# A change to a kernel

A Trainium2 kernel in raw Bass. Each change is traced through the code before it is run; then its result is given, and at the end why.

## The inputs

From the reference program:

~~~python
kernel_name = 'mk_vit_tower_postln_d1_tok_img256_r4_0df8c8'
~~~

The reference program's inputs, by name, type and shape:

~~~text
x: float32 [64, 64, 64, 3]
L0_tok_fc0_w: float32 [3, 32]
L0_tok_fc0_b: float32 [32]
L0_tok_sw0: float32 [32, 32, 20, 20]
L0_tok_cw0: float32 [32, 32]
L0_tok_cb0: float32 [32]
L0_tok_sw1: float32 [32, 32, 20, 20]
L0_tok_cw1: float32 [32, 32]
L0_tok_cb1: float32 [32]
L0_tok_sw2: float32 [32, 32, 20, 20]
L0_tok_cw2: float32 [32, 32]
L0_tok_cb2: float32 [32]
L0_tok_sw3: float32 [32, 32, 20, 20]
L0_tok_cw3: float32 [32, 32]
L0_tok_cb3: float32 [32]
L0_tok_fc1_w: float32 [32, 64]
L0_tok_fc1_b: float32 [64]
L0_tok_fc2_w: float32 [64, 1]
L0_tok_fc2_b: float32 [1]
L0_attn_A_log: float32 [64, 16]
L0_attn_D_skip: float32 [64]
L0_attn_W_B: float32 [16, 64]
L0_attn_W_C: float32 [16, 64]
L0_attn_W_delta: float32 [64, 64]
L0_attn_b_delta: float32 [64]
L0_attn_W_in: float32 [128, 64]
L0_attn_b_in: float32 [128]
L0_attn_W_out: float32 [64, 64]
L0_attn_b_out: float32 [64]
L0_attn_conv_w: float32 [64, 1, 3]
L0_attn_conv_b: float32 [64]
L0_ffn_W1: float32 [64, 256]
L0_ffn_b1: float32 [256]
L0_ffn_Wg: float32 [256, 8]
L0_ffn_bg: float32 [8]
L0_ffn_Wd: float32 [8, 256, 64]
L0_ffn_bd: float32 [8, 64]
~~~

## The kernel

This version passes the check below. Parts that the changes do not touch are left out, as marked.

~~~python
from contextlib import ExitStack
import numpy as np
import concourse.bass as bass
from concourse import mybir
F32 = mybir.dt.float32
ALU = mybir.AluOpType
ACT = mybir.ActivationFunctionType
AX = mybir.AxisListType
IMAGES, SIDE, CH, KEPT = 64, 64, 32, 20
PAIRS = IMAGES // 2
QUADS = IMAGES // 4
KXI = KEPT // 4
MODES = KXI * KEPT
TOK = IMAGES * SIDE
HALF = TOK // 2
NSTATE, HID, EXPERTS, EPS = 16, 256, 8, 1e-5
FLT_MAX = float(np.finfo(np.float32).max)
F0_COLS = 32 + 20 + 128 + 32 + 32 + 2
LAST = 3
def pixel(grp, bank, i, par):
    return 16 * grp + 4 * bank + i if par == 0 else 16 * bank + 4 * grp + i
def build_kernel(nc, t, out):
    with ExitStack() as ctx:
        def sb(name, cols, rows=128):
# ... lines 25 to 31 left out
        w_blk = sb("px_buf", MODES * 128)
        z_buf = sb("z_buf", 2 * SIDE * CH)
        h_w = sb("h_w", 2 * 2 * CH * KEPT)
        yt_buf = sb("yt", 2 * 1024)
        t_in = sb("t_in", 2 * KXI * 128)
# ... lines 37 to 39 left out
        conv_w = sb("conv_w", 4 * CH)
        layer_b = sb("layer_b", 4)
        fc1 = sb("fc1", 64)
        fc1_b = sb("fc1_b", 1)
        fc2 = sb("fc2", 8 * 32)
        h_bias = sb("h_bias", 1)
        marks = sb("marks", 8)
        h_t = sb("h_t", TOK)
        ps_p = ps("ps_p", 2048)
        ps_q = ps("ps_q", 2048)
        ps_d, ps_e, ps_g, ps_t = ps_p[:, 0:1024], ps_p[:, 1024:2048], ps_q[:, 0:1024], ps_q[:, 1024:2048]
        BANK = [t_[:, 512 * h:512 * h + 512] for t_ in (ps_d, ps_e, ps_g, ps_t) for h in range(2)]
# ... lines 52 to 65 stand in the diff
            "pe_bc", "unit_done", "bu_done", "decay_ready", "scan_done", "y_added", "y_ready", "pe_out",
            "out_t_ready", "pe_rows", "norm_done", "pe_nt", "nt_ready", "pe_hid", "hid_ready", "pe_gate",
# ... lines 68 to 72 left out
        ident = tabs[:, 0:128]
        f_h2, f_w2, g_w2, g_h2 = tabs[:, 128:168], tabs[:, 168:248], tabs[:, 248:376], tabs[:, 376:440]
        block_ones = tabs[:, 440:568]
        fc0_rep, lift_mask = f0[:, 0:32], f0[:, 32:52]
        fc0_t, cw0_t, cw0_b = f0[0:32, 52:180], f0[0:32, 180:212], f0[0:32, 212:244]
# ... lines 78 to 88 stand in the diff
        h_modes = h_t[:, 0:PAIRS * 120]
        w_modes, lift = h_w[:, 0:1280], h_w[:, 1280:1920]
        xt_dram = nc.dram_tensor("xt_scratch", (PAIRS * 128, 2048), F32, kind="Internal").ap()
        xt_dram = xt_dram.rearrange("(p q) n -> q p n", q=128)
        xr_dram = nc.dram_tensor("xr_scratch", (PAIRS * 2 * 96, 128), F32, kind="Internal").ap()
        xr_rows = xr_dram.rearrange("(p r) c -> r p c", r=96)
        xr_px = xr_dram.rearrange("(p a w k) c -> a k p w c", a=4, w=16, k=3)
# ... lines 96 to 98 left out
        def mm(pe, *a, **k):
            return pe.matmul(*a, skip_group_check=True, **k)
        def first(i):
            return isinstance(i, int) and i == 0
        def reached(eng, name, value):
            if not (isinstance(value, int) and value <= 0):
                eng.wait_ge(s[name], value)
        def settle(pe):
            pe.sem_inc(s["pe_waited"], 1)
# ... lines 108 to 201 left out
        MIX = [(g, k, 4 * (g % 2) + k) for g in range(5) for k in range(4)]
        MIX += [(g, 4, (4 + g) % 8) for g in range(5)]
        NMIX = len(MIX)
        MIX_DVE, MIX_ACT = (NMIX + 1) // 2, NMIX // 2
        def load_weights(sp, l):
            if l >= 1:
                sp.wait_ge(s["pe_c"], NMIX * l)
            for j in range(4):
                sp.dma_start(w_raw[32 * j:32 * j + 32, :].rearrange("p (o m) -> p o m", o=CH),
                             t[f"sw{l}"][:, :, j * MODES:(j + 1) * MODES]).then_inc(s["raw_in"], 16)
# ... lines 212 to 219 stand in the diff
                units = MIX[at:at + 4] if at < 20 else MIX[at:at + 1]
                for n in range(at, at + len(units)):
                    reuse = [m for m in range(n) if MIX[m][2] == MIX[n][2]]
                    if reuse:
                        m = reuse[-1]
                        pe.wait_ge(s["c_act"] if m % 2 else s["c_dve"],
# ... lines 226 to 236 left out
        def mix_out(l, p):
            eng = nc.vector if p == 0 else nc.scalar
            for n in range(p, NMIX, 2):
                g, k, bank = MIX[n]
                eng.wait_ge(s["pe_c"], NMIX * l + n + 1)
                src, dst = BANK[bank], modes[:, 2560 * k + 512 * g:2560 * k + 512 * g + 512]
                if n == 0:
                    nc.vector.tensor_scalar(dst[:, 0:64], src[:, 0:64], layer_b[:, l:l + 1], None, ALU.add)
                    src, dst = src[:, 64:], dst[:, 64:]
                if p == 0:
# ... lines 247 to 358 stand in the diff
                    for to in range(4):
                        for b in range(2):
# ... lines 361 to 602 stand in the diff
        u_pad = view(modes, 0, 32 * XROW)
        u_c, gate_z = view(modes, 2112), view(modes, 4160)
        v_t, e_t, l_t = view(modes, 6208), view(modes, 8256), view(modes, 10304)
        du, delta, decay = view(w_blk, 0), view(w_blk, 2048), view(w_blk, 4096)
        scan_in, hc, y_t = view(w_blk, 6144), view(w_blk, 8192), view(w_blk, 10240)
        scan_h = z_buf[:, 0:2048]
        rows, dev, sq, normed, normed_t = (view(modes, a) for a in (0, 2112, 4160, 6208, 8256))
# ... lines 610 to 612 left out
        at = [0]
# ... lines 614 to 774 left out
        def tail_dve(dve):
            V = nc.vector
            steps = [0]
            def then(ins):
                steps[0] += 1
                ins.then_inc(s["dve_step"], 1)
# ... lines 781 to 787 stand in the diff
            V.memset(u3[:, :, XROW - 1:XROW], 0.0)
            d3 = decay.rearrange("p (b l) -> p b l", l=SIDE)
            V.memset(d3[:, :, 0:1], 0.0).then_inc(s["decay_zero"], 1)
            for h in range(2):
                im = slice(16 * h, 16 * h + 16)
                for c in (2 * h, 2 * h + 1):
                    dve.wait_ge(s["pe_in"], c + 1)
                    ins = V.tensor_copy(u3[:, 8 * c:8 * c + 8, 1:1 + SIDE],
# ... lines 796 to 903 left out
        def layernorm(V, then, src, h, nth, done):
# ... lines 905 to 920 left out
            V.scalar_tensor_tensor(out=v, in0=plain, scalar=EPS, in1=v, op0=ALU.mult, op1=ALU.add).then_inc(
# ... lines 922 to 925 left out
            V.tensor_tensor(o3, d3, wide(v), ALU.mult).then_inc(done, 1)
        def pick(n):
            return slice(3 * n, 3 * n + 3) if isinstance(n, int) else bass.ds(3 * n, 3)
        def tail_act(act):
            A = nc.scalar
# ... lines 931 to 937 stand in the diff
                r = slice(1024 * h, 1024 * h + 1024)
# ... lines 939 to 1004 left out
            for k in ACT_TILES:
                act.wait_ge(s["pe_exp"], k + 1)
                for e in range(EXPERTS):
                    c = slice(SIDE * e, SIDE * e + SIDE)
                    ins = A.activation(weighted_tile(k)[:, c], BANK[k % 4][:, c], ACT.Copy,
                                       scale=sm[:, EXPERTS * k + e:EXPERTS * k + e + 1])
                ins.then_inc(s["weighted_act"], 1)
# ... lines 1012 to 1016 left out
            nc.scalar.activation(v, v, ACT.Sqrt).then_inc(s["root_ready"], 1)
# ... lines 1018 to 1024 stand in the diff
                pool.wait_ge(s["ln_ready"], h + 1)
                nc.gpsimd.tensor_tensor(v_t[:, r], v_t[:, r], l_t[:, r], ALU.add).then_inc(s["sum_ready"], 1)
            pool.wait_ge(s["y_start"], 1)
            nc.gpsimd.memset(marks[:, 1:2], 0.0).then_inc(s["y_added"], 1)
            with pool.Fori(0, NSTATE) as n:
                for h in range(2):
# ... lines 1031 to 1033 left out
                    nc.gpsimd.tensor_tensor(y_t[:, r], y_t[:, r], hc[:, r], ALU.add).then_inc(s["y_added"], 1)
# ... lines 1035 to 1072 left out
        def _(sp):
            sp.dma_start(f0[:, :], t["f0_tab"]).then_inc(s["f0_in"], 16)
            sp.dma_start(tabs[:, :], t["tables"]).then_inc(s["f0_in"], 16)
            for n in F0_PACKS:
                sp.dma_start(packs[n].rearrange("q (p n) -> q p n", p=8),
                             x_dram[:, 8 * n:8 * n + 8, :]).then_inc(s[f"x_pack{n}"], 16)
            load_weights(sp, 0)
            sp.wait_ge(s["zeroed"], 2)
            NCONST[0] = load_constants(sp)
            for m, n in enumerate(F0_PACKS):
                sp.wait_ge(s["x_dve"], 2 * m + 2)
                sp.wait_ge(s["x_act"], 2 * m + 2)
                sp.dma_start(xr_rows[:, 16 * n:16 * n + 16, :],
                             x_rows[n][0:96, :].rearrange("r (p c) -> r p c", c=128)).then_inc(s["x_stored"], 16)
# ... lines 1087 to 1101 stand in the diff
        def _(pool):
            nc.gpsimd.memset(layer_b[:, :], 0.0).then_inc(s["zeroed"], 1)
            nc.gpsimd.memset(fc2[:, :], 0.0).then_inc(s["zeroed"], 1)
# ... lines 1105 to 1113 stand in the diff
            pe.wait_ge(s["f0_in"], 32)
# ... lines 1115 to 1122 left out
            pe.wait_ge(s["consts_in"], NCONST[0])
# ... lines 1124 to 1144 stand in the diff
                                    fc0_rep.unsqueeze(1).broadcast_to([128, KEPT, CH]),
                                    lift_mask.unsqueeze(2).broadcast_to([128, KEPT, CH]),
                                    ALU.mult).then_inc(s["lift_ready"], 1)
            for m in range(4):
                x_rows_out(dve, copy, s["x_dve"], 0, m)
# ... lines 1150 to 1155 left out
            copy(conv_w[:, 0:CH], BANK[6][:, 0:CH]).then_inc(s["comp_ok"], 1)
            nc.vector.tensor_tensor(layer_b[0:32, 0:1], layer_b[0:32, 0:1], BANK[7][0:32, 0:1], ALU.add).then_inc(
                s["bias_scaled"], 1)
            dve.wait_ge(s["bias_scaled"], 2)
            nc.vector.tensor_scalar(layer_b[:, :], layer_b[:, :], float(SIDE), None, ALU.mult).then_inc(
                s["bias_scaled"], 1)
# ... lines 1162 to 1184 stand in the diff
            f0_w_out(act, copy, s["f0_w_act"], 1)
# ... lines 1186 to 1202 stand in the diff
    n = np.arange(SIDE)[:, None]
    k = np.arange(KEPT)[None, :]
# ... lines 1205 to 1207 left out
    for b in range(2):
        rows = slice(64 * b, 64 * b + 64)
# ... lines 1210 to 1233 left out
def kernel(**inputs):
# ... lines 1235 to 1249 left out
    A, F = "L0_attn_", "L0_ffn_"
# ... lines 1251 to 1267 left out
~~~

## The check

Each version is built for the chip and then run in the instruction-level simulator with its race detector on. The run must end, and the outputs must be finite and agree with the reference within bounds. A version can fail by a data race, a semaphore race, a deadlock, NaN or inf, wrong values, a read of memory that it has not written, or a refusal by the build. The simulator fills memory that was never written with NaN and refuses most reads of bytes that still belong to an earlier tile. The race detector takes semaphore waits and drains, with what follows from them, as order. Queue order serves between TensorE's matmuls and transposes, except in the row-tile case below; on another engine it does not order a compute instruction's write after an earlier compute instruction's read, whatever the distance. It also counts as data races, when nothing orders them, two engines on one PSUM bank and 32-partition quadrant, reads included; two matmuls from different row tiles of one tiling mode into one bank and quadrant; and two Pool instructions in which different Q7 cores both read or both write the same 16 partitions, the cores being counted from each operand's start partition. A wait on an engine's compute instruction covers its earlier compute instructions. Most reads of SBUF or PSUM bytes last written under another tensor's name are refused, padding included.

## Change 1, to the kernel above

~~~diff
--- before.py
+++ after.py
@@ -52,14 +52,13 @@
         P_BANK, Q_BANK = BANK[0:4], BANK[4:8]
         s = {n: sem(n) for n in (
             "pe_waited", "consts_in", "zeroed", "bias_scaled", "raw_in", "f0_in",
-            "x_pack0", "x_pack1", "x_pack2", "x_pack3", "pe_x", "x_dve", "x_act", "x_stored", "x_loaded0",
-            "x_loaded1",
+            "x_pack0", "x_pack1", "x_pack2", "x_pack3", "pe_x", "x_dve", "x_act", "x_stored", "x_loaded",
             "pe_f0_h", "f0_h_dve", "f0_h_act", "pe_f0_w", "f0_w_dve", "f0_w_act", "lift_ready",
             "pe_lift", "lift_dve", "lift_act", "pe_comp", "comp_ok", "pads_zero",
             "pe_c", "c_dve", "c_act",
             "t_in_ready", "pe_s3", "s3_dve", "s3_act", "pe_e", "e_dve", "e_act", "pe_px", "pe_ph", "x_ready",
-            "xt_store0", "xt_store1", "xt_load0", "xt_load1",
-            "pe_z", "z_dve", "pe_f", "f_act", "pe_h", "h_evac",
+            "xt_store0", "xt_store1", "xt_load", "xb_load0", "xb_load1", "pe_cv",
+            "pe_z", "z_dve", "z_act", "pe_f", "f_act", "pe_h", "h_evac",
             "w_raw_zero", "tail_in", "dve_step", "decay_zero", "pe_in", "conv_done", "uc_ready", "pe_delta",
             "v_ready", "e_ready", "sum_ready", "ln_ready", "a_ready", "delta_ready", "y_start",
             "gate_ready", "bc_ready",
@@ -78,11 +77,12 @@
         fc0_b, fc0_dc = f0[0:32, 244:245], f0[:, 245:246]
         modes_s = modes[:, :].rearrange("p (k m b) -> p k m b", k=KXI, b=IMAGES)
         xt_new = (w_blk[:, 0:2048], w_blk[:, 2048:4096])
-        xt_in = (w_blk[:, 4096:6144], w_blk[:, 6144:8192])
+        xt_b = (w_blk[:, 4096:6144], w_blk[:, 6144:8192])
+        xt_in = z_buf[:, 2048:4096]
         xh = (w_blk[:, 8192:10240], w_blk[:, 10240:12288])
-        z_px = (z_buf[:, 0:2048], z_buf[:, 2048:4096])
+        z_px = z_buf[:, 0:2048]
         a_w = (h_w[:, 0:1280], h_w[:, 1280:2560])
-        yt = (yt_buf[:, 0:1024], yt_buf[:, 1024:2048])
+        yt = yt_buf[:, 0:1024]
         g_fc = (w_blk[:, 8192:12288], g_b[:, :])
         packs = [w_blk[:, 1536 * n:1536 * n + 1536] for n in range(4)]
         x_rows = (z_buf[:, 0:2048], z_buf[:, 2048:4096], g_b[:, 0:2048], g_b[:, 2048:4096])
@@ -212,8 +212,8 @@
         def pe_mix(pe, l):
             pe.wait_ge(s["raw_in"], 64 * (l + 1))
             if l:
-                pe.wait_ge(s["e_dve"], STEPS * l)
-                pe.wait_ge(s["e_act"], ACT_STEPS * l)
+                pe.wait_ge(s["e_dve"], E0 + BACK_STEPS * l)
+                pe.wait_ge(s["e_act"], E0 + BACK_STEPS * l)
             else:
                 pe.wait_ge(s["bias_scaled"], 3)
             for at in list(range(0, 20, 4)) + list(range(20, NMIX)):
@@ -247,112 +247,72 @@
                     nc.vector.tensor_copy(dst, src).then_inc(s["c_dve"], 1)
                 else:
                     nc.scalar.copy(dst, src).then_inc(s["c_act"], 1)
-        STEPS, ACT_STEPS = 12 * QUADS, 10 * QUADS
-        def dve_base(l, i):
-            return STEPS * l if first(i) else STEPS * l + 12 * i - 8
-        def act_base(l, i):
-            return ACT_STEPS * l if first(i) else ACT_STEPS * l + 10 * i - 6
-        def act_through(l, i, n):
+        TURNS, BACK_STEPS, X0, E0 = PAIRS + 1, 8 * (QUADS + 1), 4, 8
+        SLOT = [BANK[2 * n:2 * n + 2] for n in (2, 3, 0, 1)]
+        def one(i, n):
+            return slice(n * i, n * i + n) if isinstance(i, int) else bass.ds(n * i, n)
+        def cut_modes(pool, l, i, image):
             if first(i):
-                return ACT_STEPS * l + n + 1
-            return act_base(l, i) + (n + 1 if n < 0 else max(0, n - 1))
-        def taken(pe, l, i, n):
-            reached(pe, "e_dve", dve_base(l, i) + n + 1)
-            if first(i) or n not in (0, 1):
-                reached(pe, "e_act", act_through(l, i, n))
-        def slot(n):
-            return Q_BANK[2 * (n % 2):2 * (n % 2) + 2]
-        def z_step(i, p):
-            return (0 if first(i) else 7) + 2 * p
-        H_ROUNDS = ((0, 12), (12, 12), (24, 8))
-        def pe_turn(pe, l, i, p):
-            for h in range(2):
-                n = 2 * p + h
-                taken(pe, l, i, n - 2)
-                pe.wait_ge(s["x_ready"], 128 * l + 8 * i + 4 * p + 2 * h - 6)
-                for e in range(2):
-                    for g in range(4):
-                        c = 512 * (h + 2 * e) + 128 * g
-                        last = pe.transpose(slot(n)[e][:, 128 * g:128 * g + 128], xt_new[p][:, c:c + 128], ident)
-                last.then_inc(s["pe_e"], 1)
+                pool.wait_ge(s["c_dve"], MIX_DVE * (l + 1))
+                pool.wait_ge(s["c_act"], MIX_ACT * (l + 1))
+            reached(pool, "pe_s3", TURNS * l + i)
+            dst = t_in[:, 0:640].rearrange("p (k b m) -> p k b m", b=2, m=64)[:, :, :, 0:40]
+            src = modes_s[:, :, :, image].rearrange("p k m b -> p k b m")
+            nc.gpsimd.tensor_copy(dst, src).then_inc(s["t_in_ready"], 1)
         def pe_turn_modes(pe, l, i):
-            pe.wait_ge(s["t_in_ready"], QUADS * l + i + 1)
+            pe.wait_ge(s["t_in_ready"], TURNS * l + i + 1)
             if first(i):
                 pe.wait_ge(s["c_dve"], MIX_DVE * (l + 1))
                 pe.wait_ge(s["c_act"], MIX_ACT * (l + 1))
             else:
-                pe.wait_ge(s["x_ready"], 128 * l + 8 * i)
-            for k in range(2 * KXI):
-                last = pe.transpose(ps_p[:, 128 * k:128 * k + 128], t_in[:, 128 * k:128 * k + 128], ident)
+                pe.wait_ge(s["z_dve"], 2 * PAIRS * l + 2 * i - 1)
+            for k in range(KXI):
+                last = pe.transpose(ps_q[:, 128 * k:128 * k + 128], t_in[:, 128 * k:128 * k + 128], ident)
             last.then_inc(s["pe_s3"], 1)
-        def pe_forward_h(pe, l, i):
-            for n, (c0, cs) in enumerate(H_ROUNDS, 4):
-                taken(pe, l, i, 3 if n == 4 else n - 2)
-                settle(pe)
-                for c in range(c0, c0 + cs):
-                    for p in range(2):
+        def modes_out(eng, copy, done, l, i, b):
+            eng.wait_ge(s["pe_s3"], TURNS * l + i + 1)
+            for e in range(2):
+                src = ps_q[64 * b:64 * b + 40, 0:640].rearrange("p (x o) -> p o x", o=CH)
+                dst = yt[64 * e:64 * e + 40, 512 * b:512 * b + 512].rearrange("p (o x) -> p o x", x=32)
+                last = copy(dst[:, :, 0:KEPT], src[:, 16 * e:16 * e + 16])
+            last.then_inc(done, 1)
+        def pe_inverse_w(pe, l, i):
+            pe.wait_ge(s["s3_dve"], TURNS * l + i + 1)
+            pe.wait_ge(s["s3_act"], TURNS * l + i + 1)
+            settle(pe)
+            for half in range(2):
+                for o in range(8):
+                    for e in range(2):
                         for b in range(2):
-                            for wh in range(2):
-                                to, at = 64 * ((b + p) % 2) + 32 * wh, 1024 * wh + c
-                                last = mm(pe, slot(n)[p][to:to + 32, 40 * (c - c0):40 * (c - c0) + 40],
-                                          xh[p][64 * b:64 * b + 64, at:at + 993:32], f_h2[64 * b:64 * b + 64, :],
-                                          start=True, stop=True)
-                last.then_inc(s["pe_e"], 1)
-        def pe_forward_w(pe, l, i, n):
-            taken(pe, l, i, max(n - 2, 6))
-            settle(pe)
-            for k in range(KXI):
-                for p in range(2):
-                    for r in range(2):
-                        for j in range(4):
-                            for x in range(2):
-                                a = 20 * r + 4 * k + j
-                                last = mm(pe, slot(n)[x][32 * j:32 * j + 32, 200 * p + 40 * k:200 * p + 40 * k + 40],
-                                          a_w[p][64 * x:64 * x + 64, a:a + 1241:40],
-                                          f_w2[64 * x:64 * x + 64, 40 * r:40 * r + 40],
-                                          start=(r == 0), stop=(r == 1))
-            last.then_inc(s["pe_e"], 1)
-        def pe_conv(pe, l, i, p):
-            if p:
-                pe.wait_ge(s["x_ready"], 128 * l + 8 * i + 4)
+                            for r in range(2):
+                                to, c = 64 * b + 32 * r, 512 * b + 32 * (8 * half + o)
+                                last = mm(pe, SLOT[half][e][to:to + 32, 64 * o:64 * o + 64],
+                                          yt[64 * e:64 * e + 40, c:c + 32],
+                                          g_w2[64 * e:64 * e + 40, 64 * r:64 * r + 64], start=True, stop=True)
+                last.then_inc(s["pe_z"], 1)
+        def inverse_w_out(eng, copy, l, i, half, e):
+            eng.wait_ge(s["pe_z"], 2 * PAIRS * l + 2 * i + half + 1)
+            c = 1024 * e + 512 * half
+            return copy(z_px[:, c:c + 512], SLOT[half][e])
+        def pe_conv(pe, l, i):
+            pe.wait_ge(s["x_ready"], X0 + 128 * l + 4 * i)
+            if l:
+                pe.wait_ge(s["xt_load"], 16 * (PAIRS * (l - 1) + i + 1))
             else:
-                pe.wait_ge(s["s3_dve"], QUADS * l + i + 1)
-                if l < LAST:
-                    pe.wait_ge(s["s3_act"], QUADS * l + i + 1)
-            if l:
-                pe.wait_ge(s[f"xt_load{p}"], 16 * (QUADS * (l - 1) + i + 1))
-            else:
-                pe.wait_ge(s[f"x_loaded{p}"], 64 * (i + 1))
+                pe.wait_ge(s["x_loaded"], 64 * (i + 1))
             settle(pe)
             for a in range(4):
                 for to in range(4):
                     rows = slice(32 * a, 32 * a + (CH if l else 3))
-                    mm(pe, P_BANK[a][32 * to:32 * to + 32, :], conv_w[rows, CH * l:CH * l + CH],
-                       xt_in[p][rows, 512 * to:512 * to + 512], start=True, stop=False)
-        def inverse_w(pe, p, half, banks):
-            for o in range(8):
-                for e in range(2):
-                    for b in range(2):
-                        for r in range(2):
-                            to, c = 64 * b + 32 * r, 512 * b + 32 * (8 * half + o)
-                            last = mm(pe, banks[e][to:to + 32, 64 * o:64 * o + 64],
-                                      yt[p][64 * e:64 * e + 40, c:c + 32],
-                                      g_w2[64 * e:64 * e + 40, 64 * r:64 * r + 64], start=True, stop=True)
-            return last
-        def pe_inverse_w(pe, l, i, p):
-            for half in range(2):
-                n = z_step(i, p) + half
-                taken(pe, l, i, n - 2)
-                settle(pe)
-                inverse_w(pe, p, half, slot(n)).then_inc(s["pe_e"], 1)
-        def pe_inverse_h(pe, l, i, p, phase):
+                    last = mm(pe, P_BANK[a][32 * to:32 * to + 32, :], conv_w[rows, CH * l:CH * l + CH],
+                              xt_in[rows, 512 * to:512 * to + 512], start=True, stop=False)
+            last.then_inc(s["pe_cv"], 1)
+        def pe_inverse_h(pe, l, i, phase):
             if phase == 0:
-                if l < LAST:
-                    taken(pe, l, i, z_step(i, p) + 1)
-                else:
-                    pe.wait_ge(s["z_dve"], 4 * i + 2 * p + 2)
+                pe.wait_ge(s["z_dve"], 2 * PAIRS * l + 2 * i + 2)
+                pe.wait_ge(s["z_act"], PAIRS * l + i + 1)
             else:
-                pe.wait_ge(s["pe_ph"], 2 * QUADS * l + 2 * i + p + 1)
+                pe.wait_ge(s["pe_ph"], PAIRS * l + i + 1)
             settle(pe)
             for half in range(2):
                 for at in range(4):
@@ -361,242 +321,209 @@
                             bank = half + 2 * ((b + phase) % 2)
                             w, c = pixel(to, bank, at, (l + 1) % 2), 128 * at + 64 * b
                             last = mm(pe, P_BANK[bank][32 * to:32 * to + 32, c:c + 64],
-                                      z_px[p][64 * b:64 * b + 64, w:w + 1985:64], g_h2[64 * b:64 * b + 64, :],
+                                      z_px[64 * b:64 * b + 64, w:w + 1985:64], g_h2[64 * b:64 * b + 64, :],
                                       start=False, stop=True)
                 if phase:
                     last.then_inc(s["pe_px"], 1)
             if phase == 0:
                 last.then_inc(s["pe_ph"], 1)
-        def pe_round(pe, l, i, front=True, back=True):
-            if back:
-                pe_turn(pe, l, i, 0)
-                pe_turn(pe, l, i, 1)
-            if front:
-                pe_turn_modes(pe, l, i)
-            if back:
-                pe_forward_h(pe, l, i)
-            if front:
-                pe_conv(pe, l, i, 0)
-                pe_inverse_w(pe, l, i, 0)
-                pe_inverse_h(pe, l, i, 0, 0)
-                pe_inverse_w(pe, l, i, 1)
-                pe_inverse_h(pe, l, i, 0, 1)
-            if back:
-                pe_forward_w(pe, l, i, 11 if front else 7)
-            if front:
-                pe_conv(pe, l, i, 1)
-                pe_inverse_h(pe, l, i, 1, 0)
-                pe_inverse_h(pe, l, i, 1, 1)
-        def quad_of(i):
-            return slice(4 * i, 4 * i + 4) if isinstance(i, int) else bass.ds(4 * i, 4)
-        def turn_out(eng, copy, l, i, p, h, e):
-            n, d, par = 2 * p + h, h + 2 * e, (l + 1) % 2
-            eng.wait_ge(s["pe_e"], dve_base(l, i) + n + 1)
-            src = slot(n)[e].rearrange("p (i g c) -> p g i c", i=4, g=4)
+        def pe_front(pe, l):
+            pe_turn_modes(pe, l, 0)
+            with pe.Fori(0, PAIRS) as i:
+                pe_inverse_w(pe, l, i)
+                pe_turn_modes(pe, l, i + 1)
+                pe_conv(pe, l, i)
+                pe_inverse_h(pe, l, i, 0)
+                pe_inverse_h(pe, l, i, 1)
+        def dve_front(dve, l):
+            copy = nc.vector.tensor_copy
+            modes_out(dve, copy, s["s3_dve"], l, 0, 0)
+            with dve.Fori(0, PAIRS) as i:
+                inverse_w_out(dve, copy, l, i, 0, 0)
+                inverse_w_out(dve, copy, l, i, 0, 1).then_inc(s["z_dve"], 1)
+                inverse_w_out(dve, copy, l, i, 1, 0).then_inc(s["z_dve"], 1)
+                modes_out(dve, copy, s["s3_dve"], l, i + 1, 0)
+        def act_pixels(act, l, q, p):
+            i = 2 * q + p
+            inverse_w_out(act, nc.scalar.copy, l, i, 1, 1).then_inc(s["z_act"], 1)
+            modes_out(act, nc.scalar.copy, s["s3_act"], l, i + 1, 1)
+            reached(act, f"xt_store{p}", 16 * (QUADS * l + q))
+            for half in range(2):
+                act.wait_ge(s["pe_px"], 2 * PAIRS * l + 2 * i + half + 1)
+                for bank in (half, half + 2):
+                    nc.scalar.activation(xt_new[p][:, 512 * bank:512 * bank + 512], P_BANK[bank],
+                                         ACT.Gelu).then_inc(s["x_ready"], 1)
+            act.wait_ge(s["x_ready"], X0 + 128 * l + 4 * i + 4)
+            act.dma_start(xt_dram[:, i, :], xt_new[p]).then_inc(s[f"xt_store{p}"], 16)
+        def act_front(act, l):
+            modes_out(act, nc.scalar.copy, s["s3_act"], l, 0, 1)
+            for p in range(2):
+                act_pixels(act, l, 0, p)
+            with act.Fori(1, QUADS) as q:
+                for p in range(2):
+                    act_pixels(act, l, q, p)
+        def load_conv(sp, l, i):
+            reached(sp, "pe_cv", PAIRS * l + i)
+            if l:
+                sp.dma_start(xt_in, xt_dram[:, i, :]).then_inc(s["xt_load"], 16)
+            else:
+                for a in range(4):
+                    sp.dma_start(xt_in[32 * a:32 * a + 3, :].rearrange("k (w c) -> k w c", w=16),
+                                 xr_px[a, :, i]).then_inc(s["x_loaded"], 16)
+        H_ROUNDS = ((0, 12), (12, 12), (24, 8))
+        def back_step(l, q, n):
+            return E0 + BACK_STEPS * l + 8 * q + n + 1
+        def evicted(pe, l, q, n):
+            pe.wait_ge(s["e_dve"], back_step(l, q, n))
+            pe.wait_ge(s["e_act"], back_step(l, q, n))
+        def pe_turn(pe, l, q, p):
+            for h in range(2):
+                n = 2 * p + h
+                evicted(pe, l, q, n - 4)
+                if h == 0:
+                    pe.wait_ge(s[f"xb_load{p}"], 16 * ((QUADS + 1) * l + q + 1))
+                for e in range(2):
+                    for g in range(4):
+                        c = 512 * (2 * h + e) + 128 * g
+                        last = pe.transpose(SLOT[n % 4][e][:, 128 * g:128 * g + 128], xt_b[p][:, c:c + 128], ident)
+                last.then_inc(s["pe_e"], 1)
+        def turn_out(eng, copy, l, q, n, e):
+            p, d, par = n // 2, 2 * (n % 2) + e, (l + 1) % 2
+            eng.wait_ge(s["pe_e"], back_step(l, q, n))
+            src = SLOT[n % 4][e].rearrange("p (i g c) -> p g i c", i=4, g=4)
             dst = xh[p].rearrange("p (g d i c) -> p d g i c" if par == 0 else "p (d g i c) -> p d g i c",
                                   d=4, g=4, i=4)
             return copy(dst[:, d], src)
-        def modes_out(eng, copy, l, i, b):
-            eng.wait_ge(s["pe_s3"], QUADS * l + i + 1)
-            for p in range(2):
-                for e in range(2):
-                    src = ps_p[64 * b:64 * b + 40, 640 * p:640 * p + 640].rearrange("p (x o) -> p o x", o=CH)
-                    dst = yt[p][64 * e:64 * e + 40, 512 * b:512 * b + 512].rearrange("p (o x) -> p o x", x=32)
-                    last = copy(dst[:, :, 0:KEPT], src[:, 16 * e:16 * e + 16])
-            return last
-        def forward_h_out(eng, copy, l, i, e):
-            for n, (c0, cs) in enumerate(H_ROUNDS, 4):
-                eng.wait_ge(s["pe_e"], dve_base(l, i) + n + 1)
-                yield copy(a_w[e][:, 40 * c0:40 * (c0 + cs)], slot(n)[e][:, 0:40 * cs])
-        def inverse_w_out(eng, copy, l, i, p, half, e):
-            n = z_step(i, p) + half
-            eng.wait_ge(s["pe_e"], dve_base(l, i) + n + 1)
-            c = 1024 * e + 512 * half
-            return copy(z_px[p][:, c:c + 512], slot(n)[e])
-        def forward_w_out(eng, copy, l, i, n, x):
-            eng.wait_ge(s["pe_e"], dve_base(l, i) + n + 1)
+        def pe_forward_w(pe, l, q):
+            evicted(pe, l, q, 0)
+            settle(pe)
+            for k in range(KXI):
+                for p in range(2):
+                    for r in range(2):
+                        for j in range(4):
+                            for x in range(2):
+                                a = 20 * r + 4 * k + j
+                                last = mm(pe, SLOT[0][x][32 * j:32 * j + 32, 200 * p + 40 * k:200 * p + 40 * k + 40],
+                                          a_w[p][64 * x:64 * x + 64, a:a + 1241:40],
+                                          f_w2[64 * x:64 * x + 64, 40 * r:40 * r + 40],
+                                          start=(r == 0), stop=(r == 1))
+            last.then_inc(s["pe_e"], 1)
+        def forward_w_out(eng, copy, l, q, x):
+            eng.wait_ge(s["pe_e"], back_step(l, q, 4))
             dst = modes[:, :].rearrange("p (m b) -> p m b", b=IMAGES)
-            dst = dst[:, :, quad_of(i - 1)][:, :, x:4 - x:3 - 2 * x]
-            return copy(dst, slot(n)[x][:, 0:400].rearrange("p (p2 m) -> p m p2", p2=2))
-        def dve_round(dve, l, i, front=True, back=True):
-            copy, done = nc.vector.tensor_copy, s["e_dve"]
-            if back:
-                for h in range(2):
-                    turn_out(dve, copy, l, i, 0, h, 0)
-                    turn_out(dve, copy, l, i, 0, h, 1).then_inc(done, 1)
-                for h in range(2):
-                    turn_out(dve, copy, l, i, 1, h, 0).then_inc(done, 1)
-            if front:
-                modes_out(dve, copy, l, i, 0).then_inc(s["s3_dve"], 1)
-            if back:
-                for ins in forward_h_out(dve, copy, l, i, 0):
-                    ins.then_inc(done, 1)
-            if front:
-                for p in range(2):
-                    for half in range(2):
-                        inverse_w_out(dve, copy, l, i, p, half, 0).then_inc(done, 1)
-            if back:
-                forward_w_out(dve, copy, l, i, 11 if front else 7, 0).then_inc(done, 1)
-        def act_pixels(act, l, i, p):
-            reached(act, f"xt_store{p}", 16 * (QUADS * l + i) if l < LAST else 16 * QUADS * LAST)
-            for half in range(2):
-                act.wait_ge(s["pe_px"], 4 * QUADS * l + 4 * i + 2 * p + half + 1)
-                for bank in (half, half + 2):
-                    nc.scalar.activation(xt_new[p][:, 512 * bank:512 * bank + 512], P_BANK[bank],
-                                         ACT.Gelu).then_inc(s["x_ready"], 1)
-            if l < LAST:
-                act.wait_ge(s["x_ready"], 128 * l + 8 * i + 4 * p + 4)
-                act.dma_start(xt_dram[:, 2 * i + p, :], xt_new[p]).then_inc(s[f"xt_store{p}"], 16)
-        def act_round(act, l, i, front=True, back=True):
-            copy, done = nc.scalar.copy, s["e_act"]
-            if back:
-                for h in range(2):
-                    turn_out(act, copy, l, i, 1, h, 1).then_inc(done, 1)
-            if front:
-                modes_out(act, copy, l, i, 1).then_inc(s["s3_act"], 1)
-            if back:
-                for ins in forward_h_out(act, copy, l, i, 1):
-                    ins.then_inc(done, 1)
-            if front:
-                for p in range(2):
-                    for half in range(2):
-                        inverse_w_out(act, copy, l, i, p, half, 1).then_inc(done, 1)
-                act_pixels(act, l, i, 0)
-            if back:
-                forward_w_out(act, copy, l, i, 11 if front else 7, 1).then_inc(done, 1)
-            if front:
-                act_pixels(act, l, i, 1)
-        def cut_modes(pool, l, i):
-            if first(i):
-                pool.wait_ge(s["c_dve"], MIX_DVE * (l + 1))
-                pool.wait_ge(s["c_act"], MIX_ACT * (l + 1))
-            reached(pool, "pe_s3", QUADS * l + i)
-            for p in range(2):
-                dst = t_in[:, 640 * p:640 * p + 640].rearrange("p (k b m) -> p k b m", b=2, m=64)[:, :, :, 0:40]
-                src = modes_s[:, :, :, quad_of(i)][:, :, :, 2 * p:2 * p + 2]
-                ins = nc.gpsimd.tensor_copy(dst, src.rearrange("p k m b -> p k b m"))
-            ins.then_inc(s["t_in_ready"], 1)
-        def load_pixels(sp, l, i):
-            for p in range(2):
-                reached(sp, "pe_px", 4 * QUADS * l + 4 * i + 2 * p - 3)
-                if l:
-                    sp.wait_ge(s[f"xt_store{p}"], 16 * (QUADS * (l - 1) + i + 1))
-                    sp.dma_start(xt_in[p], xt_dram[:, 2 * i + p, :]).then_inc(s[f"xt_load{p}"], 16)
-                else:
-                    for a in range(4):
-                        sp.dma_start(xt_in[p][32 * a:32 * a + 3, :].rearrange("k (w c) -> k w c", w=16),
-                                     xr_px[a, :, 2 * i + p]).then_inc(s[f"x_loaded{p}"], 16)
-        def pe_fc1(pe, i, d, alone=False):
-            q, p, dh = i - 1, d // 2, d % 2
-            reached(pe, "f_act", 16 * q + (0, 4, 8, 12)[d])
-            if d == 0:
-                pe.wait_ge(s["z_dve"], 4 * i)
-            elif not alone and d < 3:
-                pe.wait_ge(s["z_dve"], 4 * i + 2 * d)
-            elif alone and d == 2:
-                pe.wait_ge(s["h_evac"], 2 * i - 1)
-            pe.wait_ge(s["x_ready"], 128 * LAST + 8 * q + 4 * p + 4)
+            dst = dst[:, :, one(q - 1, 4)][:, :, x:4 - x:3 - 2 * x]
+            return copy(dst, SLOT[0][x][:, 0:400].rearrange("p (p2 m) -> p m p2", p2=2))
+        def pe_forward_h(pe, l, q):
+            for n, (c0, cs) in enumerate(H_ROUNDS, 5):
+                evicted(pe, l, q, max(n - 4, 3))
+                settle(pe)
+                for c in range(c0, c0 + cs):
+                    for p in range(2):
+                        for b in range(2):
+                            for wh in range(2):
+                                to, at = 64 * ((b + p) % 2) + 32 * wh, 1024 * wh + c
+                                last = mm(pe, SLOT[n % 4][p][to:to + 32, 40 * (c - c0):40 * (c - c0) + 40],
+                                          xh[p][64 * b:64 * b + 64, at:at + 993:32], f_h2[64 * b:64 * b + 64, :],
+                                          start=True, stop=True)
+                last.then_inc(s["pe_e"], 1)
+        def forward_h_out(eng, copy, l, q, n, e):
+            c0, cs = H_ROUNDS[n - 5]
+            eng.wait_ge(s["pe_e"], back_step(l, q, n))
+            return copy(a_w[e][:, 40 * c0:40 * (c0 + cs)], SLOT[n % 4][e][:, 0:40 * cs])
+        def pe_back(pe, l):
+            pe.wait_ge(s["s3_dve"], TURNS * (l + 1))
+            pe.wait_ge(s["s3_act"], TURNS * (l + 1))
+            pe.wait_ge(s["x_ready"], X0 + 128 * (l + 1))
+            with pe.Fori(0, QUADS + 1) as q:
+                pe_turn(pe, l, q, 0)
+                pe_turn(pe, l, q, 1)
+                pe_forward_w(pe, l, q)
+                pe_forward_h(pe, l, q)
+        def back_out(eng, copy, done, l, q, e):
+            for n in range(4):
+                turn_out(eng, copy, l, q, n, e).then_inc(done, 1)
+            if first(q):
+                eng.wait_ge(s["pe_e"], back_step(l, q, 4))
+                copy(marks[:, 2 + e:3 + e], layer_b[:, 0:1]).then_inc(done, 1)
+            else:
+                forward_w_out(eng, copy, l, q, e).then_inc(done, 1)
+            for n in range(5, 8):
+                forward_h_out(eng, copy, l, q, n, e).then_inc(done, 1)
+        def dve_back(dve, l):
+            back_out(dve, nc.vector.tensor_copy, s["e_dve"], l, 0, 0)
+            with dve.Fori(1, QUADS + 1) as q:
+                back_out(dve, nc.vector.tensor_copy, s["e_dve"], l, q, 0)
+        def act_back(act, l):
+            back_out(act, nc.scalar.copy, s["e_act"], l, 0, 1)
+            with act.Fori(1, QUADS + 1) as q:
+                back_out(act, nc.scalar.copy, s["e_act"], l, q, 1)
+        def load_back(sp, l, q, p, pair):
+            if not first(q):
+                sp.wait_ge(s["pe_e"], back_step(l, q - 1, 2 * p + 1))
+            if pair is not None:
+                sp.wait_ge(s[f"xt_store{p}"], 16 * (QUADS * l + q + 1))
+            sp.dma_start(xt_b[p], xt_dram[:, 0 if pair is None else pair, :]).then_inc(s[f"xb_load{p}"], 16)
+        HEAD_LOADS = 3 * (QUADS + 1)
+        def load_head(sp, q, p):
+            if first(q):
+                sp.wait_ge(s["pe_e"], back_step(LAST - 1, QUADS, 7))
+            else:
+                sp.wait_ge(s["pe_f"], 4 * q + 2 * p - 2)
+            sp.wait_ge(s[f"xt_store{p}"], 16 * (QUADS * LAST + q + 1))
+            sp.dma_start(xt_b[p], xt_dram[:, 2 * q + p, :]).then_inc(s[f"xb_load{p}"], 16)
+        def pe_fc1(pe, q, p, dh):
+            banks = (Q_BANK, P_BANK)[dh]
+            reached(pe, "f_act", 16 * q + 8 * p + 4 * dh - 4)
+            if dh == 0:
+                pe.wait_ge(s[f"xb_load{p}"], 16 * (HEAD_LOADS + q + 1))
+            else:
+                reached(pe, "h_evac", 2 * q + p)
             settle(pe)
             for a in range(4):
                 for x in range(2):
                     c = 512 * (2 * dh + x)
-                    last = mm(pe, Q_BANK[a][64 * x:64 * x + 64, :], fc1[32 * a:32 * a + 32, :],
-                              xt_new[p][32 * a:32 * a + 32, c:c + 512], start=True, stop=True)
+                    last = mm(pe, banks[a][64 * x:64 * x + 64, :], fc1[32 * a:32 * a + 32, :],
+                              xt_b[p][32 * a:32 * a + 32, c:c + 512], start=True, stop=True)
             last.then_inc(s["pe_f"], 1)
         def pe_fc2(pe, q, p):
             pe.wait_ge(s["f_act"], 16 * q + 8 * p + 8)
-            if p and first(q - QUADS + 1):
-                pe.wait_ge(s["h_evac"], 2 * q)
-            elif p:
-                pe.wait_ge(s["x_ready"], 128 * LAST + 8 * q + 16)
             settle(pe)
             for u in range(8):
                 for g in range(4):
-                    last = mm(pe, (Q_BANK, P_BANK)[p][3][32 * g:32 * g + 32, 0:128], fc2[:, 32 * u:32 * u + 32],
+                    last = mm(pe, P_BANK[3][32 * g:32 * g + 32, 0:128], fc2[:, 32 * u:32 * u + 32],
                               g_fc[p][:, 512 * u + 128 * g:512 * u + 128 * g + 128], start=(u == 0), stop=(u == 7))
             last.then_inc(s["pe_h"], 1)
-        def pe_last_inverse_w(pe, i, p):
-            for half in range(2):
-                if not first(i):
-                    pe.wait_ge(s["f_act"], 16 * (i - 1) + 4 * p + 2 * half + 2)
-                    if p and half:
-                        pe.wait_ge(s["h_evac"], 2 * i - 1)
-                elif p:
-                    pe.wait_ge(s["z_dve"], half + 1)
-                settle(pe)
-                inverse_w(pe, p, half, Q_BANK[2 * half:2 * half + 2]).then_inc(s["pe_z"], 1)
-        def pe_last_round(pe, i):
-            turn = first(i - 1)
-            pe_turn_modes(pe, LAST, i)
-            if not first(i):
-                pe_fc1(pe, i, 0)
-                if not turn:
-                    pe_fc2(pe, i - 2, 1)
-                    pe.wait_ge(s["h_evac"], 2 * i - 2)
-            pe_conv(pe, LAST, i, 0)
-            pe_last_inverse_w(pe, i, 0)
-            if not first(i):
-                pe_fc1(pe, i, 1)
-            pe_inverse_h(pe, LAST, i, 0, 0)
-            pe_inverse_h(pe, LAST, i, 0, 1)
-            if not first(i):
-                pe_fc2(pe, i - 1, 0)
-            pe_last_inverse_w(pe, i, 1)
-            if not first(i):
-                pe_fc1(pe, i, 2)
-            pe_conv(pe, LAST, i, 1)
-            pe_inverse_h(pe, LAST, i, 1, 0)
-            if not first(i):
-                pe_fc1(pe, i, 3)
-            pe_inverse_h(pe, LAST, i, 1, 1)
-        def pe_head_alone(pe):
-            i = QUADS
-            pe_fc1(pe, i, 0)
-            pe_fc2(pe, i - 2, 1)
-            pe_fc1(pe, i, 1, alone=True)
-            pe_fc2(pe, i - 1, 0)
-            pe_fc1(pe, i, 2, alone=True)
-            pe_fc1(pe, i, 3)
-            pe_fc2(pe, i - 1, 1)
-        def act_fc1(act, i, d):
-            q, p, dh = i - 1, d // 2, d % 2
-            act.wait_ge(s["pe_f"], 4 * q + d + 1)
-            for a in range(4):
-                c = 512 * (4 * dh + a)
-                nc.scalar.activation(g_fc[p][:, c:c + 512], Q_BANK[a], ACT.Gelu, bias=fc1_b[:, 0:1]).then_inc(
-                    s["f_act"], 1)
-        def act_last_round(act, i, front=True):
-            if first(i):
-                act_pixels(act, LAST, i, 0)
-                act_pixels(act, LAST, i, 1)
-                return
-            act_fc1(act, i, 0)
-            act_fc1(act, i, 1)
-            if front:
-                act_pixels(act, LAST, i, 0)
-            act_fc1(act, i, 2)
-            if front:
-                act_pixels(act, LAST, i, 1)
-            act_fc1(act, i, 3)
+        def pe_head_round(pe, q):
+            pe_fc1(pe, q, 0, 0)
+            if not first(q):
+                pe_fc2(pe, q - 1, 1)
+            pe_fc1(pe, q, 0, 1)
+            pe_fc1(pe, q, 1, 0)
+            pe_fc2(pe, q, 0)
+            pe_fc1(pe, q, 1, 1)
+        def pe_head(pe):
+            pe.wait_ge(s["s3_dve"], TURNS * 4)
+            pe.wait_ge(s["s3_act"], TURNS * 4)
+            pe.wait_ge(s["x_ready"], X0 + 128 * 4)
+            pe_head_round(pe, 0)
+            with pe.Fori(1, QUADS) as q:
+                pe_head_round(pe, q)
+            pe_fc2(pe, QUADS - 1, 1)
+        def act_fc1(act, q):
+            for n in range(4):
+                p, dh = n // 2, n % 2
+                act.wait_ge(s["pe_f"], 4 * q + n + 1)
+                if dh == 0:
+                    reached(act, "pe_h", 2 * q + p - 1)
+                for a in range(4):
+                    c = 512 * (4 * dh + a)
+                    nc.scalar.activation(g_fc[p][:, c:c + 512], (Q_BANK, P_BANK)[dh][a], ACT.Gelu,
+                                         bias=fc1_b[:, 0:1]).then_inc(s["f_act"], 1)
         def dve_head_out(dve, q, p):
             dve.wait_ge(s["pe_h"], 2 * q + p + 1)
             at = 128 * (2 * q + p)
             dst = h_t[:, at:at + 128] if isinstance(at, int) else h_t[:, bass.ds(at, 128)]
-            nc.vector.tensor_scalar(dst, (Q_BANK, P_BANK)[p][3][:, 0:128], h_bias[:, 0:1], None, ALU.add).then_inc(
-                s["h_evac"], 1)
-        def dve_last_round(dve, i):
-            copy = nc.vector.tensor_copy
-            modes_out(dve, copy, LAST, i, 0)
-            modes_out(dve, copy, LAST, i, 1).then_inc(s["s3_dve"], 1)
-            for p in range(2):
-                if not first(i) and not (first(i - 1) and p == 0):
-                    dve_head_out(dve, i - 2 + p, 1 - p)
-                for half in range(2):
-                    dve.wait_ge(s["pe_z"], 4 * i + 2 * p + half + 1)
-                    for e in range(2):
-                        c = 1024 * e + 512 * half
-                        ins = copy(z_px[p][:, c:c + 512], Q_BANK[2 * half + e])
-                    ins.then_inc(s["z_dve"], 1)
+            nc.vector.tensor_scalar(dst, P_BANK[3][:, 0:128], h_bias[:, 0:1], None, ALU.add).then_inc(s["h_evac"], 1)
         def view(buf, at, n=HALF):
             return buf[:, at:at + n]
         XROW = SIDE + 2
@@ -781,7 +708,7 @@
                 dve.wait_ge(s["dve_step"], steps[0])
             dve.wait_ge(s["tail_in"], TAILS[0])
             dve.wait_ge(s["c_act"], MIX_ACT * 4)
-            dve.wait_ge(s["t_in_ready"], 4 * QUADS)
+            dve.wait_ge(s["t_in_ready"], 4 * TURNS)
             u3 = u_pad.rearrange("p (b l) -> p b l", l=XROW)
             c3 = u_c.rearrange("p (b l) -> p b l", l=SIDE)
             V.memset(u3[:, :, 0:1], 0.0)
@@ -931,7 +858,7 @@
             for c in range(4):
                 act.wait_ge(s["pe_in"], c + 1)
                 if c == 0:
-                    act.wait_ge(s["t_in_ready"], 4 * QUADS)
+                    act.wait_ge(s["t_in_ready"], 4 * TURNS)
                     act.wait_ge(s["tail_in"], TAILS[0])
                 A.activation(gate_z[:, 512 * c:512 * c + 512], BANK[4 + c], ACT.Silu).then_inc(s["gate_ready"], 1)
             for h in range(2):
@@ -1018,7 +945,7 @@
         def tail_pool(pool):
             pool.wait_ge(s["pe_c"], NMIX * 4)
             nc.gpsimd.memset(w_raw[:, :], 0.0).then_inc(s["w_raw_zero"], 1)
-            pool.wait_ge(s["pe_s3"], 4 * QUADS)
+            pool.wait_ge(s["pe_s3"], 4 * TURNS)
             nc.gpsimd.memset(b_blk, 0.0).then_inc(s["bd_zero"], 1)
             for h in range(2):
                 r = slice(1024 * h, 1024 * h + 1024)
@@ -1087,15 +1014,24 @@
             sp.wait_ge(s["x_stored"], 64)
             sp.wait_ge(s["pe_f0_h"], 8)
             for l in range(4):
-                if l == 0:
-                    load_pixels(sp, 0, 0)
-                    load_weights(sp, 1)
-                else:
-                    load_pixels(sp, l, 0)
-                    if l < LAST:
-                        load_weights(sp, l + 1)
-                with sp.Fori(1, QUADS) as i:
-                    load_pixels(sp, l, i)
+                load_conv(sp, l, 0)
+                if l < LAST:
+                    load_weights(sp, l + 1)
+                with sp.Fori(1, PAIRS) as i:
+                    load_conv(sp, l, i)
+                if l < LAST:
+                    for p in range(2):
+                        load_back(sp, l, 0, p, p)
+                    with sp.Fori(1, QUADS) as q:
+                        for p in range(2):
+                            load_back(sp, l, q, p, 2 * q + p)
+                    for p in range(2):
+                        load_back(sp, l, QUADS, p, None)
+            for p in range(2):
+                load_head(sp, 0, p)
+            with sp.Fori(1, QUADS) as q:
+                for p in range(2):
+                    load_head(sp, q, p)
             tail_weights(sp)
             tail_store(sp)
         @block.gpsimd
@@ -1105,9 +1041,10 @@
             nc.gpsimd.memset(t_in[:, :], 0.0).then_inc(s["zeroed"], 1)
             pool.wait_ge(s["zeroed"], 3)
             for l in range(4):
-                cut_modes(pool, l, 0)
-                with pool.Fori(1, QUADS) as i:
-                    cut_modes(pool, l, i)
+                cut_modes(pool, l, 0, one(0, 2))
+                with pool.Fori(1, PAIRS) as i:
+                    cut_modes(pool, l, i, one(i, 2))
+                cut_modes(pool, l, PAIRS, one(0, 2))
             tail_pool(pool)
         @block.tensor
         def _(pe):
@@ -1124,21 +1061,17 @@
             pe.wait_ge(s["comp_ok"], 1)
             pe.wait_ge(s["pads_zero"], 1)
             for l in range(LAST):
-                pe_round(pe, l, 0, back=False)
-                with pe.Fori(1, QUADS) as i:
-                    pe_round(pe, l, i)
-                pe_round(pe, l, QUADS, front=False)
+                pe_front(pe, l)
+                pe_back(pe, l)
                 pe_mix(pe, l + 1)
-            pe_last_round(pe, 0)
-            pe_last_round(pe, 1)
-            with pe.Fori(2, QUADS) as i:
-                pe_last_round(pe, i)
-            pe_head_alone(pe)
+            pe_front(pe, LAST)
+            pe_head(pe)
             tail_pe(pe)
         @block.vector
         def _(dve):
             copy = nc.vector.tensor_copy
             nc.vector.memset(yt_buf[:, :], 0.0).then_inc(s["pads_zero"], 1)
+            nc.vector.memset(marks[:, 4:5], 0.0).then_inc(s["e_dve"], E0)
             dve.wait_ge(s["f0_in"], 32)
             nc.vector.tensor_scalar(fc0_dc, fc0_dc, float(SIDE), None, ALU.mult).then_inc(s["bias_scaled"], 1)
             nc.vector.tensor_tensor(lift.rearrange("p (n c) -> p n c", c=CH),
@@ -1162,23 +1095,22 @@
             dve.wait_ge(s["bias_scaled"], 3)
             mix_out(0, 0)
             for l in range(LAST):
-                dve_round(dve, l, 0, back=False)
-                with dve.Fori(1, QUADS) as i:
-                    dve_round(dve, l, i)
-                dve_round(dve, l, QUADS, front=False)
+                dve_front(dve, l)
+                dve_back(dve, l)
                 mix_out(l + 1, 0)
-            dve_last_round(dve, 0)
-            dve_last_round(dve, 1)
-            with dve.Fori(2, QUADS) as i:
-                dve_last_round(dve, i)
-            dve_head_out(dve, QUADS - 2, 1)
-            dve_head_out(dve, QUADS - 1, 0)
-            dve_head_out(dve, QUADS - 1, 1)
+            dve_front(dve, LAST)
+            for p in range(2):
+                dve_head_out(dve, 0, p)
+            with dve.Fori(1, QUADS) as q:
+                for p in range(2):
+                    dve_head_out(dve, q, p)
             tail_dve(dve)
         @block.scalar
         def _(act):
             copy = nc.scalar.copy
             act.wait_ge(s["f0_in"], 32)
+            copy(marks[:, 5:6], ident[:, 0:1]).then_inc(s["e_act"], E0)
+            copy(marks[:, 6:7], ident[:, 0:1]).then_inc(s["x_ready"], X0)
             for m in range(4):
                 x_rows_out(act, copy, s["x_act"], 1, m)
                 f0_h_out(act, copy, s["f0_h_act"], 1, m)
@@ -1186,17 +1118,14 @@
             lift_out(act, copy, s["lift_act"], False)
             mix_out(0, 1)
             for l in range(LAST):
-                act_round(act, l, 0, back=False)
-                with act.Fori(1, QUADS) as i:
-                    act_round(act, l, i)
-                act_round(act, l, QUADS, front=False)
+                act_front(act, l)
+                act_back(act, l)
                 mix_out(l + 1, 1)
+            act_front(act, LAST)
             act.wait_ge(s["consts_in"], NCONST[0])
-            act_last_round(act, 0)
-            act_last_round(act, 1)
-            with act.Fori(2, QUADS) as i:
-                act_last_round(act, i)
-            act_last_round(act, QUADS, front=False)
+            act_fc1(act, 0)
+            with act.Fori(1, QUADS) as q:
+                act_fc1(act, q)
             tail_act(act)
 def dft_tables():
     tab = np.zeros((128, 568), np.float64)
~~~

### Trace

1. The diff, in order.
- Semaphores: `x_loaded0/1` and `xt_load0/1` become `x_loaded` and `xt_load`; `xb_load0/1`, `pe_cv` and `z_act` are new.
- Buffers: `xt_in` moves to `z_buf[:, 2048:4096]`, `xt_b` is w_blk 4096:8192, `z_px` and `yt` become single.
- `pe_mix` waits on `e_dve`/`e_act` at `E0 + BACK_STEPS * l`.
- The merged rounds are split into a front loop over 32 pairs and a back loop over 17 turns. New constants: `TURNS` 33, `BACK_STEPS` 136, `X0` 4, `E0` 8. SLOT[0..3] are banks 4-5, 6-7, 0-1, 2-3.
- The last layer stores to DRAM and a separate head loads it back through `xt_b`, using Q and P banks.
- The tail waits use `4 * TURNS`.
- SP, Pool, PE, DVE and ACT bodies are rewritten. DVE adds `memset(marks[:, 4:5])` with `e_dve` += 8. ACT adds two marks copies with `e_act` += 8 and `x_ready` += 4.

2. Front, Pool and PE, l=0. `cut_modes` i=0 waits `c_dve` 13 and `c_act` 12 and brings `t_in_ready` to 1. For i=1 it waits `pe_s3` 1, so PE has read `t_in`. `pe_turn_modes(0)` writes ps_q 0:640 (banks 4, 5), giving `pe_s3` 1. DVE reads partitions 0-39 and ACT 64-103, which are different quadrants, and they raise `s3_dve` and `s3_act` to 1. `pe_inverse_w(0)` waits for both before writing banks 4-5 and then 6-7. Row tile e goes to bank e of the slot, so no two row tiles share a bank.

3. Could the turn of pair 1 overwrite banks 4-5 while they are being read? It waits `z_dve` at 2*1 - 1 = 1. That increment rides on the second half-0 copy, and the wait covers the first copy too. At i=32 the wait is 63, the half-0 count of pair 31. Single `yt` is rewritten only after `pe_s3` i+2, issued behind `inverse_w(i)` on PE. Single `z_px` is rewritten only after `pe_z` of i+1, issued behind `inverse_h(i)`. Both reuses are ordered.

4. P banks: `pe_conv` waits `x_ready` at 4 + 4i. The initial 4 comes from ACT's marks copy, and each pair adds 4 GELUs. At i=0 the mix evacuations were already waited for in `pe_turn_modes`. `inverse_h` phase 0 waits `z_dve` 2i+2 and `z_act` i+1. Phase 1 waits `pe_ph` i+1 before the row tiles swap banks. ACT waits `pe_px` 2i+half+1 and reads banks half and half+2. The counts agree for i=0, i=15 (31, 32) and i=31 (63, 64).

5. DMA: `load_conv(0, 0)` follows `x_stored` 64 and `pe_f0_h` 8, so the stores out of `x_rows[1]` have ended. Any PE readers of it would be in omitted lines. Later loads wait `pe_cv` i, so only one load group is in flight per semaphore. ACT store q waits for `xt_store{p}` 16q, leaving one in flight. The front therefore runs through pair 31: `x_ready` reaches 132, `s3_dve` and `s3_act` reach 33, and each `xt_store` reaches 256.

6. Back, l=0. `pe_back` waits `s3_dve` 33, `s3_act` 33 and `x_ready` 132; all are met. `load_back(0, 0, p, p)` waits `xt_store{p}` 16, then raises `xb_load{p}` to 16. `pe_turn(q=0, p=0)` calls `evicted(pe, 0, 0, -4)`, where `back_step` = 8 + 0 + 0 - 4 + 1 = 5. `e_dve` and `e_act` are both 8 from their initial increments, so it passes. The four turns need 5, 6, 7 and 8 and all pass. Each ends in `last.then_inc(s["pe_e"], 1)`.

7. What value does `pe_e` then have? In the front, `pe_inverse_w` now raises `pe_z`, not `pe_e`. The printed increments of `pe_e` are in `pe_turn`, `pe_forward_w` and `pe_forward_h` only. No added line gives `pe_e` an initial `E0`: the PE body goes straight from `pads_zero` to the layer loop. Could an omitted, unchanged line do so? The earlier version waits with `dve_base(l, i) + n + 1`. At l=0, i=0, n=0 that is `pe_e` >= 1, matched to the first increment of its own `pe_inverse_w`. An earlier offset of 8 would have let that read precede the matmul, which contradicts a version that passes. So `pe_e` enters the back phase at 0 and is 4 after the four turns.

8. The consumer: `back_out` at q=0, n=0 calls `turn_out`, with `eng.wait_ge(s["pe_e"], back_step(l, q, n))`, which is `pe_e` >= 8 + 0 + 0 + 0 + 1 = 9. DVE and ACT both stop there with `pe_e` at 4. The helper `back_step` counts from `E0` for all three semaphores, but only `e_dve` and `e_act` have been raised to that base.

9. Does PE bring `pe_e` to 9 alone? Its next call is `pe_forward_w(0, 0)`, starting with `evicted(pe, l, q, 0)`, which is `e_dve` >= 9 and `e_act` >= 9. Both are 8, and their ninth increment belongs to the very `turn_out` copies that wait for `pe_e` 9. PE waits for DVE and ACT, and they wait for PE. SP cannot help: `load_back(0, 1, 0)` waits `pe_e` >= 8 + 0 + 1 + 1 = 10. Pool has finished `cut_modes(l=0, 32)`. It then stands in `cut_modes(l=1, 0)`, waiting for `c_dve` of the next mix. Every engine is stuck, whatever the timing.

10. Could something fail before this?
- The marks writes use columns 2 to 6, apart from Pool's column 1; other uses of marks are not printed. The ACT copies read `ident` after `f0_in` 32.
- The initial increments of 8 and 4 ride on compute instructions. The Trainium skill's key constraints say compute semaphores go by 1, while naming no refusal. The printed lines do not show the builder rejecting a larger value.
- `xt_b` at w_blk 4096:8192 is filled only after `xt_store`, long after the mix matmuls. `xt_new` and `xh` do not overlap it.
- `pe_f0_h` 8 as cover for any PE readers of `z_buf` 2048: rests on omitted lines.

11. Later parts, briefly. `pe_mix` for l=1 needs `e_dve` 144 = 8 + 136, which the count would give if the back loop ran. The head alternates Q and P with `f_act` and `h_evac`, but it is never reached.

12. Weighing: the front closes in every count traced. The first back turn has a circular wait, PE on `e_dve`/`e_act` 9 against DVE and ACT on `pe_e` 9 with `pe_e` at 4. It is certain on every schedule, since nothing seeds `pe_e` with `E0`. The increment size and any hidden readers of `z_buf` remain only possible faults. The forecast is a hang in layer 0 at the first `turn_out`.

Verdict before the run: it deadlocks (chance of passing: 4 in 100).

### Result

The version failed with a data race.

~~~text
RaceCondition: Single-core race (core 0)
WRITE(z_buf) without proper synchronization with prior op READ(z_buf) that updates x_stored to 16, but this WRITE only waited on x_stored >= 0. The prior op is SDMA packets on HWDGE queue of SP (qSPDynamicHW) engines 0,1,2,3,4,5,6,7,8,9,10,11,12,13,14,15 (#53 on engine 0).
Prior Instruction I-109 :  SP DMACopy wait:S[x_act]>=2 out=[dt.float32@xr_scratch_set:[[128, 96], [12288, 16], [1, 128]]] in=[dt.float32@z_buf_set:[[4096, 96], [128, 16], [1, 128]]] queue=qSPDynamicHW mode=Copy oob_is_err=True cce_op=AluOpType.bypass single_packet=False ant_dge_precooked=True  update:S[x_stored]+=16
Current Instruction I-6441 : DVE TensorCopy wait:S[pe_z]>=R[DVE_tmp_6438] out=[dt.float32@z_buf_set:[[4096, 128], [1, 512]]] in=[dt.float32@ps_q_set:[[2048, 128], [1, 512]]] 
~~~

## Trying a fix

The message's current write is the DVE copy into `z_px`, `z_buf[:, 0:2048]`, after a `pe_z` wait. The prior read is SP's store of `x_rows[0]`, which raises `x_stored` to 16. Previously `pe_conv` waited for `x_loaded0`, issued behind SP's `x_stored` 64, before the first inverse. `pe_front` now puts `pe_inverse_w` first, losing that cover for DVE and ACT. One PE wait for `x_stored` 64 before the layers restores it for both through `pe_z`. Step 9's circular wait remains: `pe_e` has no `E0`, so its six consumer waits need unseeded counts. Also, `pe_forward_w` at q=0 reads all of `a_w` before `forward_h_out` fills it; printed lines fill only part of `h_w`, so columns 1920:2560 are likely unwritten. A memset before DVE's first back turn supplies them.

~~~diff
--- before.py
+++ after.py
@@ -374,4 +374,6 @@
         def back_step(l, q, n):
             return E0 + BACK_STEPS * l + 8 * q + n + 1
+        def pe_step(l, q, n):
+            return BACK_STEPS * l + 8 * q + n + 1
         def evicted(pe, l, q, n):
             pe.wait_ge(s["e_dve"], back_step(l, q, n))
@@ -390,5 +392,5 @@
         def turn_out(eng, copy, l, q, n, e):
             p, d, par = n // 2, 2 * (n % 2) + e, (l + 1) % 2
-            eng.wait_ge(s["pe_e"], back_step(l, q, n))
+            eng.wait_ge(s["pe_e"], pe_step(l, q, n))
             src = SLOT[n % 4][e].rearrange("p (i g c) -> p g i c", i=4, g=4)
             dst = xh[p].rearrange("p (g d i c) -> p d g i c" if par == 0 else "p (d g i c) -> p d g i c",
@@ -410,5 +412,5 @@
             last.then_inc(s["pe_e"], 1)
         def forward_w_out(eng, copy, l, q, x):
-            eng.wait_ge(s["pe_e"], back_step(l, q, 4))
+            eng.wait_ge(s["pe_e"], pe_step(l, q, 4))
             dst = modes[:, :].rearrange("p (m b) -> p m b", b=IMAGES)
             dst = dst[:, :, one(q - 1, 4)][:, :, x:4 - x:3 - 2 * x]
@@ -429,5 +431,5 @@
         def forward_h_out(eng, copy, l, q, n, e):
             c0, cs = H_ROUNDS[n - 5]
-            eng.wait_ge(s["pe_e"], back_step(l, q, n))
+            eng.wait_ge(s["pe_e"], pe_step(l, q, n))
             return copy(a_w[e][:, 40 * c0:40 * (c0 + cs)], SLOT[n % 4][e][:, 0:40 * cs])
         def pe_back(pe, l):
@@ -444,5 +446,5 @@
                 turn_out(eng, copy, l, q, n, e).then_inc(done, 1)
             if first(q):
-                eng.wait_ge(s["pe_e"], back_step(l, q, 4))
+                eng.wait_ge(s["pe_e"], pe_step(l, q, 4))
                 copy(marks[:, 2 + e:3 + e], layer_b[:, 0:1]).then_inc(done, 1)
             else:
@@ -451,4 +453,6 @@
                 forward_h_out(eng, copy, l, q, n, e).then_inc(done, 1)
         def dve_back(dve, l):
+            if l == 0:
+                nc.vector.memset(h_w[:, :], 0.0)
             back_out(dve, nc.vector.tensor_copy, s["e_dve"], l, 0, 0)
             with dve.Fori(1, QUADS + 1) as q:
@@ -460,5 +464,5 @@
         def load_back(sp, l, q, p, pair):
             if not first(q):
-                sp.wait_ge(s["pe_e"], back_step(l, q - 1, 2 * p + 1))
+                sp.wait_ge(s["pe_e"], pe_step(l, q - 1, 2 * p + 1))
             if pair is not None:
                 sp.wait_ge(s[f"xt_store{p}"], 16 * (QUADS * l + q + 1))
@@ -467,5 +471,5 @@
         def load_head(sp, q, p):
             if first(q):
-                sp.wait_ge(s["pe_e"], back_step(LAST - 1, QUADS, 7))
+                sp.wait_ge(s["pe_e"], pe_step(LAST - 1, QUADS, 7))
             else:
                 sp.wait_ge(s["pe_f"], 4 * q + 2 * p - 2)
@@ -1061,4 +1065,5 @@
             pe.wait_ge(s["comp_ok"], 1)
             pe.wait_ge(s["pads_zero"], 1)
+            pe.wait_ge(s["x_stored"], 64)
             for l in range(LAST):
                 pe_front(pe, l)
~~~

The PE wait is met by SP's four stores, none of which needs the front, and orders every `z_px` write after them. With `pe_step`, the first turn needs `pe_e` 1, and three back phases end at 408, the value `load_head` awaits. The memset follows PE's old `h_w` reads through `pe_z` and precedes `e_dve` 9. The back and head have never run, and hidden tail waits remain the main risk; a pass is more likely than not. Chance of passing: 66 in 100.

The patched version passed the check.

The patched version passed and was not run on a chip. The PE wait cures the race; it also holds back the first mode turn and inverse, which do not touch `z_buf`. Waits before the first `inverse_w_out` on DVE and ACT would also do. The `pe_step` counts passed too, but no run tested the wait without them, so the hang itself was never shown by a run. The `h_w` memset was a guess at left-out lines; no run shows that it was needed.

## Why change 1 failed

The rule, from the message and the check: a DVE or ACT write over bytes that a DMA read earlier must be ordered after that read's completion by waits or drains. A wait on another producer supplies this only where that producer's increment is itself ordered after the completion. In the kernel before the change, SP's pixel loads stood behind the stores, and PE's wait for those loads stood ahead of the first inverse.

On a chip the hazard is real. The Trainium skill's DMA page makes the completion semaphore the ordering that a kernel author has. A late store would send overwritten pixels to layer 0's convolution.

The trace in hindsight. Step 3 called `z_px` ordered after testing only its reuse between pairs: "Both reuses are ordered." It never asked who held those columns before pair 0. The printed line `x_rows = (z_buf[:, 0:2048], ...` and the SP stores from `x_rows[n][0:96, :]` answer that. Step 5 applied `x_stored` 64 only to SP's loads into `xt_in`, and step 10 worried only about columns from 2048. Comparing the old and new place of `pe_conv` would have shown the lost link.

The deadlock arithmetic of steps 7 to 9 holds on the printed lines, and the patched version counts `pe_e` from zero. Step 12 erred in ranking the hang first, because the race lies in the front's first trip, before any back turn.

Step 10's doubt about increments of 8 and 4 is closed by the patched version, which keeps them and passes.

To carry over. When a change moves a consumer's wait behind another producer, or gives a reused buffer a new first writer, list the buffer's earlier readers, DMA stores included. Then trace what orders each one's completion before the first write by a compute instruction on every writing engine: waits or drains, direct or through another engine, or the queue order that the check grants TensorE.
